# A change to a kernel

A Trainium2 kernel in raw Bass. Each change is traced through the code before it is run; then its result is given, and at the end why.

## The inputs

The reference program's inputs, by name, type and shape:

~~~text
x: float32 [4, 1024, 256]
ctx_2048: float32 [4, 77, 512]
mask_BxS2_ik0: int32 [4, 77]
L0_attn_Wq: float32 [256, 256]
L0_attn_bq: float32 [256]
L0_attn_Wk: float32 [256, 256]
L0_attn_bk: float32 [256]
L0_attn_Wv: float32 [256, 256]
L0_attn_bv: float32 [256]
L0_attn_Wo: float32 [256, 256]
L0_attn_bo: float32 [256]
L0_attn_ln_g: float32 [256]
L0_attn_ln_b: float32 [256]
L0_xattn_b: float32 [1]
L0_ffn_router_w: float32 [256, 8]
L0_ffn_up_w: float32 [8, 256, 1024]
L0_ffn_down_w: float32 [8, 1024, 256]
~~~

## The kernel

This version passes the check below. Parts that the changes do not touch are left out, as marked.

~~~python
from contextlib import ExitStack
import concourse.bass as bass
from concourse import mybir
F32 = mybir.dt.float32
F16 = mybir.dt.float16
BF16 = mybir.dt.bfloat16
I32 = mybir.dt.int32
# ... lines 8 to 14 stand in the diff
TB = N // P
NT = B * TB
LH, LD = 16, 16
HPC = P // LD
XH, XD = 8, 32
XPC = P // XD
KEYS = 77
CTX = 2 * C
EXP, TOPK, HID = 8, 4, 1024
HC = HID // P
SLOTS = 256
SB = SLOTS // P
# ... lines 27 to 30 left out
ROWS = B * N + TRASH
FLAT = XH * KEYS
FCH = -(-FLAT // P)
ROW = 2 * C + 2 * EXP
# ... lines 35 to 43 stand in the diff
TRANS_BATCH = 7 * TB
SMALL_SETUP = CC
SMALL_BATCH = CC + 2 + CC + 4 * TB
SPAN = [(c * P // KEYS, -(-min((c + 1) * P, FLAT) // KEYS)) for c in range(FCH)]
SPAN_MAX = max(b - a for a, b in SPAN)
SEGMENTS = [(c, max(c * P, h * KEYS) - c * P, h, max(c * P, h * KEYS) - h * KEYS,
             min((c + 1) * P, (h + 1) * KEYS) - max(c * P, h * KEYS))
            for c in range(FCH) for h in range(*SPAN[c])]
# ... lines 52 to 60 left out
def layer_kernel(nc, x, ctx, mask, Wq, bq, Wk, bk, Wv, bv, Wo, bo, ln_g, ln_b, xb, router, up, down, out):
    rows = nc.dram_tensor("token_rows", [ROWS, ROW // 2], F32, kind="Internal").ap()
    acc = nc.dram_tensor("token_sums", [ROWS, C], F32, kind="Internal").ap()
    with ExitStack() as all_:
        def keep(name, shape, dt):
            return all_.enter_context(nc.sbuf_tensor(name, shape, dt))
        k = {
            "wu": keep("w_up", [P, EXP, 2, CC, HID], F16),
            "wd": keep("w_down", [P, EXP, 2, HC, C], F16),
# ... lines 70 to 88 left out
def attention(nc, k, rows, acc, x, ctx, mask, Wq, bq, Wk, bk, Wv, bv, Wo, bo, ln_g, ln_b, xb, router, up, down):
    st = ExitStack()
    with st:
        def sb(name, shape, dt=F32):
            return st.enter_context(nc.sbuf_tensor(name, shape, dt))
        def ps(name, shape, dt=F32):
            return st.enter_context(nc.psum_tensor(name, shape, dt))
        def sem(name):
            return st.enter_context(nc.semaphore(name))
# ... lines 98 to 104 left out
        W8 = sb("W8", [P, 2048])
# ... lines 106 to 115 left out
        vx = sb("vx", [P, FCH, SPAN_MAX, XD + 1])
# ... lines 117 to 121 left out
        pT = sb("pT", [P, 2, FCH, P])
# ... lines 123 to 140 left out
        le = sb("le", [P, TB, EXP])
        both = pr[:, :, :, :].rearrange("p r h k -> p (r h k)")[:, 0:2 * TB * EXP * EXP].rearrange(
            "p (r t e j) -> p r t e j", r=2, t=TB, e=EXP)
        cmpa, cmpb = both[:, 0], both[:, 1]
# ... lines 145 to 151 stand in the diff
        wsc = sb("wsc", [P, 1])
        trans = [ps(f"trans{i}", [P, 4, P]) for i in range(2)]
        small = [ps(f"small{i}", [P, 512]) for i in range(2)]
        big = [ps(f"big{i}", [P, 1024]) for i in range(2)]
# ... lines 156 to 158 left out
        setup_loaded, setup_loaded2 = sem("setup_loaded"), sem("setup_loaded2")
        consts, zeros_ready = sem("consts"), sem("zeros_ready")
        x_loaded, ctx_loaded, mask_loaded, w_loaded = sem("x_loaded"), sem("ctx_loaded"), sem("mask_loaded"), sem("w_loaded")
        rows_stored, acc_stored = sem("rows_stored"), sem("acc_stored")
        trans_ready, trans_copied = sem("trans_ready"), sem("trans_copied")
        small_ready, small_free = sem("small_ready"), sem("small_free")
        lnbb_ready, woT_ready = sem("lnbb_ready"), sem("woT_ready")
        vx_loaded, mask_ready, pool_step = sem("vx_loaded"), sem("mask_ready"), sem("pool_step")
        qkv_ready, qk_ready, v_ready = sem("qkv_ready"), sem("qk_ready"), sem("v_ready")
        qm_ready, qs_ready, qe_ready, kmx_ready = sem("qm_ready"), sem("qs_ready"), sem("qe_ready"), sem("kmx_ready")
        km2_ready, kdiag_ready, ks_ready, ke_ready = sem("km2_ready"), sem("kdiag_ready"), sem("ks_ready"), sem("ke_ready")
        rst_ready = sem("rst_ready")
        rden_ready, o_ready = sem("rden_ready"), sem("o_ready")
        xc_ready = sem("xc_ready")
        stat_ready, mv_ready, ve_ready, rstd_ready = sem("stat_ready"), sem("mv_ready"), sem("ve_ready"), sem("rstd_ready")
        z_ready, x1_ready = sem("z_ready"), sem("x1_ready")
        lg_ready, xm_ready, xmb_ready, s_ready, p_ready = sem("lg_ready"), sem("xm_ready"), sem("xmb_ready"), sem("s_ready"), sem("p_ready")
# ... lines 176 to 183 stand in the diff
        acc_out = acc[0:B * N, :].rearrange("(b t p) c -> b p t c", p=P, t=TB)
        up_in = up.rearrange("e (c p) h -> e p c h", p=P)
        down_in = down.rearrange("e (c p) d -> e p c d", p=P)
        def lone(eng):
            eng.sem_inc(passed[eng], 1)
        def one(ap, b):
            a = ap[bass.ds(b, 1)]
# ... lines 191 to 195 left out
        def _(sp):
            for w, mat in enumerate((Wq, Wk, Wv, Wo)):
                sp.dma_start(w_nat[:, w, :, :], mat.rearrange("(o p) c -> p o c", p=P)).then_inc(setup_loaded, 16)
            for w, vec in enumerate((bq, bk, bv)):
                sp.dma_start(bias[:, w * C:(w + 1) * C], vec.partition_broadcast(P)).then_inc(setup_loaded2, 16)
            sp.dma_start(cvec[:, :], bo.partition_broadcast(P)).then_inc(setup_loaded2, 16)
            sp.dma_start(bcol[:, :], xb.partition_broadcast(P)).then_inc(setup_loaded2, 16)
            sp.dma_start(gb[:, 0, :], ln_g.rearrange("(c p) -> p c", p=P), allow_slow_non_contiguous=True).then_inc(setup_loaded2, 16)
            sp.dma_start(gb[:, 1, :], ln_b.rearrange("(c p) -> p c", p=P), allow_slow_non_contiguous=True).then_inc(setup_loaded2, 16)
            sp.dma_start(rw[:, :, :], router.rearrange("(c p) e -> p c e", p=P)).then_inc(setup_loaded2, 16)
            sp.dma_start(ctx_sb[:, :], ctx[0, :, 0:C]).then_inc(ctx_loaded, 16)
            sp.dma_start(mint[:, :], mask[0:1, :]).then_inc(mask_loaded, 16)
            sp.dma_start(W8[:, :].rearrange("p (c h) -> p c h", c=CC), up_in[0]).then_inc(w_loaded, 16)
            def load_values(of_batch):
                for c, p, h, key, n in SEGMENTS:
                    sp.dma_start(vx[p:p + n, c, h - SPAN[c][0], 0:XD], of_batch[key:key + n, C + h * XD:C + (h + 1) * XD]).then_inc(vx_loaded, 16)
            sp.wait_ge(consts, CONST_STEPS)
            load_values(ctx[0])
            sp.wait_ge(zeros_ready, 2)
            for j in range(SB):
                sp.dma_start(rows[B * N + j * P:B * N + (j + 1) * P, :], zero16).then_inc(rows_stored, 16)
                sp.dma_start(acc[B * N + j * P:B * N + (j + 1) * P, :], zero32).then_inc(acc_stored, 16)
# ... lines 218 to 224 stand in the diff
            def store(b):
                sp.wait_ge(x2_ready, TB * b + TB)
                sp.dma_start(acc_out[b] if isinstance(b, int) else one(acc_out, b), Q[:, :, :]).then_inc(acc_stored, 16)
                sp.wait_ge(hi_ready, TB * b + TB)
                sp.wait_ge(lo_ready, TB * b + TB)
                sp.wait_ge(gates_ready, b + 1)
# ... lines 231 to 243 stand in the diff
                next_piece(B - 1, q)
            store(B - 1)
            sp.wait_ge(acc_stored, 16 * (SB + B))
            sp.wait_ge(rows_stored, 16 * (SB + B))
        @block.gpsimd
        def _(pool):
            steps = [0]
            def done(ins):
                steps[0] += 1
                ins.then_inc(consts, 1)
                pool.wait_ge(consts, steps[0])
            done(pool.memset(ident[:, :], 0.0))
            done(pool.affine_select(out=ident[:, :], in_=ident[:, :], compare_op=ALU.not_equal, fill=1.0,
                                    base=0, pattern=[[-1, P]], channel_multiplier=1))
            done(pool.memset(ones[:, :], 1.0))
# ... lines 259 to 264 stand in the diff
            for c, (h0, h1) in enumerate(SPAN):
                col = vx[:, c, 0:h1 - h0, XD]
                done(pool.memset(col, 1.0))
                done(pool.affine_select(out=col, in_=col, compare_op=ALU.is_ge, fill=0.0, base=c * P - h0 * KEYS,
# ... lines 269 to 276 left out
                                        base=d - 1, pattern=[[d, heads]], channel_multiplier=-1))
            for c in range(CC):
                done(pool.tensor_copy(state[:, c, P:P + HPC], bsel[:, :]))
            done(pool.memset(lower[:, :, :], 1.0))
# ... lines 281 to 290 stand in the diff
                lone(pool)
                pool.tensor_scalar(ve[:, kind, i:i + 1], mv[:, kind, i, 1:2], LN_EPS, None, ALU.add).then_inc(ve_ready, 1)
                pool.wait_ge(ve_ready, n)
                pool.tensor_tensor(rstd[:, kind, i:i + 1], ve[:, kind, i:i + 1], nhalf[:, 0:1], ALU.pow).then_inc(rstd_ready, 1)
            with pool.Fori(0, B) as b:
                pool.wait_ge(mask_loaded, 16 * b + 16)
                lone(pool)
                pool.tensor_scalar(mrow[:, :], mint[:, :], -1.0, 1.0, ALU.mult, ALU.add).then_inc(pool_step, 1)
                pool.wait_ge(pool_step, 1 + b)
                lone(pool)
                for h in range(XPC):
                    ins = pool.tensor_scalar(mbf[:, h, :], mrow[:, :], MASKED, None, ALU.mult)
                ins.then_inc(mask_ready, 1)
                for i in range(TB):
                    if i == 0:
# ... lines 306 to 319 stand in the diff
                        pool.tensor_tensor(Q[:, i, :].rearrange("p (c d) -> p c d", c=CC), Q[:, i, :].rearrange("p (c d) -> p c d", c=CC),
# ... lines 321 to 326 stand in the diff
                for o in range(CC):
                    use = w * CC + o
                    act.wait_ge(trans_ready, use + 1)
                    dst = wqkv[:, :, w * C + o * P:w * C + (o + 1) * P] if w < 3 else woT[:, :, o * P:(o + 1) * P]
                    act.activation(dst, trans[use % 2][:, 0:CC, :], ACT.Copy).then_inc(trans_copied, 1)
            def copy_stage(b, stage, i, scale=1.0):
                s = trans_use(stage, i)
                act.wait_ge(trans_ready, TRANS_SETUP + TRANS_BATCH * b + s + 1)
                act.activation(tT[:, i % 2, :, :], trans[s % 2][:, 0:CC, :], ACT.Copy, scale=scale).then_inc(trans_copied, 1)
            def copy_probs(b, part, j):
                s = 3 * TB + CROSS[part, j]
# ... lines 338 to 349 stand in the diff
                        copy_stage(b, 0, i)
# ... lines 351 to 357 stand in the diff
                        act.wait_ge(ks_ready, b + 1)
# ... lines 359 to 375 stand in the diff
                        copy_probs(b, "pb", i - 3)
                    if 2 <= i < TB + 2:
                        act.wait_ge(s_ready, TB * b + i - 1)
                        act.activation(pr[:, (i - 2) % 2, :, :], pr[:, (i - 2) % 2, :, :], ACT.Exp).then_inc(p_ready, 1)
                for i in range(TB):
                    copy_stage(b, 4, i)
                    act.activation(XR[:, i, 0:C], Q[:, i, :], ACT.Copy, scale=XSCALE).then_inc(hi_ready, 1)
# ... lines 383 to 385 left out
        def _(dve):
# ... lines 387 to 390 left out
            dve.wait_ge(consts, CONST_STEPS)
            for c in range(CC):
                dve.tensor_scalar(kdiag[:, c, :], ones[:, :], gb[:, 1, c:c + 1], None, ALU.mult).then_inc(lnbb_ready, 1)
            for c in range(CC):
                dve.wait_ge(small_ready, c + 1)
# ... lines 396 to 409 stand in the diff
                dve.tensor_copy(at, wcl[:, :])
# ... lines 411 to 422 stand in the diff
                dve.wait_ge(stat_ready, n + 1)
                lone(dve)
                dve.bn_aggr(mv[:, kind, i, :], stat[:, i % 2, :]).then_inc(mv_ready, 1)
            def norm(b, kind, i, tile, ready):
                dve.wait_ge(rstd_ready, 3 * TB * b + TB * kind + i + 1)
                dve.tensor_scalar(tile, tile, mv[:, kind, i, 0:1], rstd[:, kind, i:i + 1], ALU.subtract, ALU.mult).then_inc(ready, 1)
            with dve.Fori(0, B) as b:
                for c in range(CC):
                    kt = small_wait(b, c)
                    dve.tensor_tensor(kbd[:, c, :, :], kt[:, 0:KEYS].unsqueeze(1).to_broadcast([P, XPC, KEYS]),
                                      hsel[:, :].unsqueeze(2).to_broadcast([P, XPC, KEYS]), ALU.mult).then_inc(small_free, 1)
                dve.wait_ge(rows_stored, 16 * (SB + b))
# ... lines 435 to 444 stand in the diff
                    dve.tensor_tensor(K[:, i, :], src[:, C:2 * C], bias[:, C:2 * C], ALU.add).then_inc(qk_ready, 1)
                    dve.tensor_tensor(V[:, i, :, 0:P], src[:, 2 * C:3 * C].rearrange("p (c d) -> p c d", c=CC),
                                      bias[:, 2 * C:3 * C].rearrange("p (c d) -> p c d", c=CC), ALU.add).then_inc(v_ready, 1)
                    q3 = Q[:, i, :].rearrange("p (h d) -> p h d", h=LH)
                    dve.wait_ge(qk_ready, 2 * n + 2)
                    dve.tensor_reduce(qm[:, i % 2, :], q3, AX_X, ALU.max).then_inc(qm_ready, 1)
                    if i == 0:
                        dve.tensor_copy(kmx[:, :], K[:, 0, :]).then_inc(kmx_ready, 1)
                    else:
                        dve.wait_ge(kmx_ready, n)
# ... lines 455 to 462 stand in the diff
                for c in range(CC):
                    dve.tensor_scalar(kdiag[:, c, :], ident[:, :], km2[:, c:c + 1], None, ALU.mult).then_inc(kdiag_ready, 1)
                kb = small_wait(b, CC + 1)
                for g in range(2):
# ... lines 467 to 473 stand in the diff
                    dve.wait_ge(rst_ready, CC * b + c + 1)
                    dve.scalar_tensor_tensor(out=state[:, c, 0:P].rearrange("p (h d) -> p h d", h=HPC),
                                             in0=sp_[:, 0:P].rearrange("p (h d) -> p h d", h=HPC), scalar=rst[:, c:c + 1],
                                             in1=bsel[:, :].unsqueeze(2).to_broadcast([P, HPC, LD]),
                                             op0=ALU.mult, op1=ALU.mult).then_inc(small_free, 1)
                for i in range(TB + 1):
                    if i < TB:
# ... lines 481 to 486 left out
                        dve.tensor_tensor(K[:, i, :].rearrange("p (c h d) -> p c h d", c=CC, h=HPC),
                                          o[:, :, 0:P].rearrange("p c (h d) -> p c h d", h=HPC),
                                          rd.unsqueeze(3).to_broadcast([P, CC, HPC, LD]), ALU.mult).then_inc(small_free, 1)
                        dve.wait_ge(small_free, SMALL_SETUP + SMALL_BATCH * b + s + 1)
# ... lines 491 to 503 stand in the diff
                        dve.wait_ge(xc_ready, n + 1)
                        dve.tensor_tensor(V[:, i, :, 0:P], y[:, 0:C].rearrange("p (c d) -> p c d", c=CC),
                                          X[:, i, :].rearrange("p (c d) -> p c d", c=CC), ALU.add).then_inc(small_free, 1)
                        dve.wait_ge(small_free, SMALL_SETUP + SMALL_BATCH * b + 2 * CC + 2 + TB + i + 1)
                        stats_src = V[:, i, :, 0:P]
                        dve.bn_stats(stat[:, i % 2, :], stats_src).then_inc(stat_ready, 1)
                        dve.wait_ge(stat_ready, 3 * TB * b + TB + i + 1)
                        lone(dve)
                        dve.bn_aggr(mv[:, 1, i, :], stat[:, i % 2, :]).then_inc(mv_ready, 1)
# ... lines 513 to 524 stand in the diff
                        dve.wait_ge(lg_ready, n + 1)
                        dve.tensor_reduce(xm[:, i % 2, :], lg, AX_X, ALU.max).then_inc(xm_ready, 1)
                        dve.wait_ge(xm_ready, n + 1)
                        dve.tensor_scalar(xmb[:, i % 2, :], xm[:, i % 2, :], bcol[:, 0:1], None, ALU.add).then_inc(xmb_ready, 1)
                        dve.wait_ge(xmb_ready, n + 1)
                        dve.scalar_tensor_tensor(out=pr[:, i % 2, :, :], in0=lg, scalar=bcol[:, 0:1],
                                                 in1=xmb[:, i % 2, :].unsqueeze(2).to_broadcast([P, XH, KEYS]),
                                                 op0=ALU.add, op1=ALU.subtract).then_inc(s_ready, 1)
                    j = i - 3
                    if j >= 0:
# ... lines 535 to 539 left out
                        dve.tensor_tensor(Q[:, j, :].rearrange("p (h d) -> p h d", h=XH), o[:, :, 0:XD],
                                          xr8[:, j % 2, :].unsqueeze(2).to_broadcast([P, XH, XD]), ALU.mult).then_inc(small_free, 1)
# ... lines 542 to 550 left out
                for i in range(TB):
                    n = TB * b + i
                    dve.wait_ge(hi_ready, n + 1)
                    dve.scalar_tensor_tensor(out=XR[:, i, C:2 * C], in0=Q[:, i, :], scalar=XSCALE, in1=XR[:, i, 0:C],
                                             op0=ALU.mult, op1=ALU.subtract).then_inc(lo_ready, 1)
# ... lines 556 to 562 left out
                dve.tensor_reduce(lm[:, :], L[:, :, :], AX_X, ALU.max).then_inc(route_step, 1)
# ... lines 564 to 566 left out
                dve.tensor_tensor(le[:, :, :], L[:, :, :], lm[:, :].unsqueeze(2).to_broadcast([P, TB, EXP]), ALU.subtract).then_inc(le_shift, 1)
                dve.wait_ge(route_step, r0 + 3)
                dve.tensor_tensor(cmpb[:, :, :, :], cmpb[:, :, :, :], lower[:, :, :].unsqueeze(1).to_broadcast([P, TB, EXP, EXP]), ALU.mult).then_inc(route_step, 1)
                dve.wait_ge(route_step, r0 + 4)
                dve.tensor_tensor(cmpa[:, :, :, :], cmpa[:, :, :, :], cmpb[:, :, :, :], ALU.add).then_inc(route_step, 1)
                dve.wait_ge(route_step, r0 + 5)
                dve.tensor_reduce(rk[:, :, :], cmpa[:, :, :, :], AX_X, ALU.add).then_inc(route_step, 1)
                dve.wait_ge(route_step, r0 + 6)
                dve.tensor_copy(k["rank"][:, :, bass.ds(TB * b, TB)].rearrange("p e t -> p t e"), rk[:, :, :])
                dve.wait_ge(le_ready, b + 1)
                dve.scalar_tensor_tensor(out=le[:, :, :], in0=rk[:, :, :], scalar=float(TOPK), in1=le[:, :, :],
                                         op0=ALU.is_lt, op1=ALU.mult).then_inc(route_step, 1)
                dve.wait_ge(route_step, r0 + 7)
                dve.tensor_reduce(gsum[:, 0, :], le[:, :, :], AX_X, ALU.add).then_inc(route_step, 1)
# ... lines 581 to 583 left out
                dve.tensor_tensor(XR[:, :, 2 * C:ROW].bitcast(F32), le[:, :, :],
                                  gsum[:, 1, :].unsqueeze(2).to_broadcast([P, TB, EXP]), ALU.mult).then_inc(gates_ready, 1)
        @block.tensor
        def _(pe):
            pe.wait_ge(consts, CONST_STEPS)
# ... lines 589 to 604 left out
            with pe.Fori(0, B) as b:
# ... lines 606 to 643 left out
                for c in range(CC):
                    dst = small_slot(CC + 2 + c)
                    for i in range(TB):
                        if c == 0 and i % 4 == 0:
                            pe.wait_ge(ke_ready, 2 * b + i // 4 + 1)
                        ins = pe.matmul(dst[:, 0:P + 1], K[:, i, c * P:(c + 1) * P], V[:, i, c, :], start=(i == 0), stop=(i == TB - 1))
                    ins.then_inc(small_ready, 1)
                for i in range(TB + 1):
# ... lines 652 to 654 left out
                    if i >= 1:
# ... lines 656 to 659 left out
                        dst = small_slot(2 * CC + 2 + j)
                        for c in range(CC):
                            ins = pe.matmul(dst[:, c * (P + HPC):(c + 1) * (P + HPC)], qT[:, c, :], state[:, c, :], start=True, stop=True)
                        ins.then_inc(small_ready, 1)
                for i in range(TB + 1):
# ... lines 665 to 667 left out
                    if i >= 1:
# ... lines 669 to 672 left out
                        dst = small_slot(2 * CC + 2 + TB + j)
                        for c in range(CC):
                            ins = pe.matmul(dst[:, 0:C], zT[:, c, :], woT[:, c, :], start=(c == 0), stop=(c == CC - 1))
# ... lines 676 to 679 left out
                for i in range(TB + 4):
# ... lines 681 to 684 left out
                    if 0 <= j < TB:
                        pe.wait_ge(p_ready, TB * b + j + 1)
                        flat = pr[:, j % 2, :, :].rearrange("p h k -> p (h k)")
                        for part, chunks in (("pa", range(4)), ("pb", range(4, FCH))):
                            s = 3 * TB + CROSS[part, j]
# ... lines 690 to 695 left out
                    if 0 <= j < TB:
# ... lines 697 to 699 left out
                        for c in range(CC):
                            dst = big[j % 2][:, LOGIT0 + c * XPC * KEYS:LOGIT0 + (c + 1) * XPC * KEYS]
                            pe.matmul(dst, x1T[:, c, :], kbd[:, c, :, :].rearrange("p h k -> p (h k)"), start=True, stop=False)
                            ins = pe.matmul(dst, one16[:, :], mbf[:, :, :].rearrange("p h k -> p (h k)"), start=False, stop=True)
                        ins.then_inc(lg_ready, 1)
                    j = i - 4
                    if 0 <= j < TB:
                        pe.wait_ge(trans_copied, TRANS_SETUP + TRANS_BATCH * b + 3 * TB + CROSS["pb", j] + 1)
                        dst = small_slot(2 * CC + 2 + 2 * TB + j)
                        for c, (h0, h1) in enumerate(SPAN):
                            n = min(P, FLAT - c * P)
                            ins = pe.matmul(dst[:, h0 * (XD + 1):h1 * (XD + 1)], pT[0:n, j % 2, c, :],
                                            vx[0:n, c, 0:h1 - h0, :].rearrange("p h d -> p (h d)"),
                                            start=(c == 0), stop=(c == FCH - 1), skip_group_check=True)
                        ins.then_inc(small_ready, 1)
                for i in range(TB + 1):
# ... lines 716 to 718 left out
                    if i >= 1:
                        j = i - 1
                        x2T = copied(4, j)
                        dst = small_slot(2 * CC + 2 + 3 * TB + j)
                        for c in range(CC):
                            ins = pe.matmul(dst[:, 0:EXP], x2T[:, c, :], rw[:, c, :], start=(c == 0), stop=(c == CC - 1))
                        ins.then_inc(small_ready, 1)
def routing(nc, k):
    st = ExitStack()
    with st:
        def sb(name, shape, dt=F32):
            return st.enter_context(nc.sbuf_tensor(name, shape, dt))
        def sem(name):
            return st.enter_context(nc.semaphore(name))
        PER = N * B // SLOTS
        HALF = NT // 2
        rank, ones, ident = k["rank"], k["ones"], k["ident"]
        chosen = sb("chosen", [P, EXP, NT])
        before = sb("before", [P, P])
# ... lines 738 to 771 left out
        fac = sb("fac", [P, 3, EXP])
# ... lines 773 to 775 left out
        made, dve_step, chosen_ready, counts_ready = sem("made"), sem("dve_step"), sem("chosen_ready"), sem("counts_ready")
        hot_ready, table_step = sem("hot_ready"), sem("table_step")
# ... lines 778 to 782 left out
            def done(ins):
                n[0] += 1
                ins.then_inc(made, 1)
                pool.wait_ge(made, n[0])
# ... lines 787 to 802 left out
        def _(dve):
            n = [0]
            def done(ins):
                n[0] += 1
                ins.then_inc(dve_step, 1)
                dve.wait_ge(dve_step, n[0])
# ... lines 809 to 812 left out
            done(dve.tensor_scalar(steps256[:, :], iof[:, 0:PER], float(SLOTS), None, ALU.mult))
# ... lines 814 to 817 left out
            done(dve.tensor_tensor_scan(flat(incl), flat(reset), total, 0.0, ALU.mult, ALU.add))
            done(dve.tensor_tensor(cmpt[:, :, :], incl[:, :, NT - 1:NT].to_broadcast([P, EXP, PER]),
                                   steps256[:, :].unsqueeze(1).to_broadcast([P, EXP, PER]), ALU.is_gt))
            done(dve.tensor_reduce(tiles[:, :], cmpt[:, :, :], AX_X, ALU.add))
            done(dve.tensor_tensor_scan(endt[:, :], ones[:, 0:EXP], tiles[:, :], 0.0, ALU.mult, ALU.add))
            done(dve.tensor_tensor(start[:, :], endt[:, :], tiles[:, :], ALU.subtract))
            done(dve.tensor_tensor(flat(pos), flat(incl), total, ALU.subtract))
            done(dve.tensor_tensor(flat(pos), flat(pos), prefix, ALU.add))
            done(dve.tensor_scalar(start[:, :], start[:, :], float(SLOTS), None, ALU.mult))
            done(dve.tensor_tensor(pos[:, :, :], pos[:, :, :], start[:, :].unsqueeze(2).to_broadcast([P, EXP, NT]), ALU.add))
            for j in range(TOPK):
                done(dve.scalar_tensor_tensor(out=picked[:, :, :].rearrange("p t e -> p e t"), in0=rank[:, :, :], scalar=float(j),
                                              in1=pos[:, :, :], op0=ALU.is_equal, op1=ALU.mult))
                done(dve.tensor_reduce(posk[:, j, :], picked[:, :, :], AX_X, ALU.add))
# ... lines 832 to 837 left out
            for h in range(2):
                for j in range(TOPK):
                    for t in range(HALF):
# ... lines 841 to 844 left out
                        dve.tensor_scalar(hi_hot[:, q % RING, :], io16[:, :], hif[:, j, T:T + 1], val[:, t:t + 1],
                                          ALU.is_equal, ALU.mult).then_inc(hot_ready, 1)
# ... lines 847 to 849 left out
            done(dve.tensor_reduce(te[:, :], cmpe[:, :, :], AX_X, ALU.add))
            done(dve.tensor_scalar(te[:, :], te[:, :], float(EXP - 1), None, ALU.min))
            done(dve.tensor_copy(k["tile_expert"][:, :], te[:, :]))
            done(dve.tensor_tensor(hot[:, :, :], te[:, :].unsqueeze(2).to_broadcast([P, ETILES, EXP]),
                                   eiof[:, :].unsqueeze(1).to_broadcast([P, ETILES, EXP]), ALU.is_equal))
            done(dve.reciprocal(inv[:, :], k["wpow"][:, :]))
# ... lines 856 to 863 stand in the diff
                done(dve.tensor_reduce(dst[:, :], tmp[:, :, :], AX_X, ALU.add))
            done(dve.tensor_tensor(k["pick"][:, :, :], hot[:, :, :], fac[:, 2, :].unsqueeze(1).to_broadcast([P, ETILES, EXP]), ALU.mult))
            dve.wait_ge(table_step, TOPK * NT)
            done(dve.tensor_scalar(late[:, :], table[1][:, 0:EBLOCKS], 0.0, float(HALF * P), ALU.is_gt, ALU.mult))
            done(dve.tensor_tensor(late[:, :], table[1][:, 0:EBLOCKS], late[:, :], ALU.add))
            done(dve.tensor_tensor(token[:, :], table[0][:, 0:EBLOCKS], late[:, :], ALU.add))
            done(dve.scalar_tensor_tensor(out=empty[:, :], in0=token[:, :], scalar=0.0, in1=pad[:, :], op0=ALU.is_equal, op1=ALU.mult))
            done(dve.scalar_tensor_tensor(out=k["slot_row"][:, :], in0=token[:, :], scalar=-1.0, in1=empty[:, :], op0=ALU.add, op1=ALU.add))
        @block.tensor
        def _(pe):
# ... lines 874 to 878 left out
            for q in range(TOPK * NT):
                half, at = divmod(q, TOPK * HALF)
                pe.wait_ge(hot_ready, 2 * q + 2)
                pe.matmul(table[half][:, 0:EBLOCKS], lo_hot[:, q % RING, :], hi_hot[:, q % RING, :],
                          start=(at == 0), stop=(at == TOPK * HALF - 1)).then_inc(table_step, 1)
def experts(nc, k, rows, acc):
    st = ExitStack()
    with st:
        def sb(name, shape, dt=F32):
            return st.enter_context(nc.sbuf_tensor(name, shape, dt))
        def ps(name, shape, dt=F32):
            return st.enter_context(nc.psum_tensor(name, shape, dt))
        def sem(name):
            return st.enter_context(nc.semaphore(name))
# ... lines 893 to 906 left out
        xg_loaded = [sem(f"xg_loaded{i}") for i in range(2)]
        y_added = [sem(f"y_added{i}") for i in range(2)]
        xt_ready, xt_copied, up_ready, gelu_ready = sem("xt_ready"), sem("xt_copied"), sem("up_ready"), sem("gelu_ready")
        hh_ready, hl_ready, down_ready, y_ready = sem("hh_ready"), sem("hl_ready"), sem("down_ready"), sem("y_ready")
        gather_rows_ready, add_rows_ready = sem("gather_rows_ready"), sem("add_rows_ready")
        gp_ready, gate_ready, table_loaded = sem("gp_ready"), sem("gate_ready"), sem("warm_ready")
        passed = {e: sem(f"tiles_passed_{i}") for i, e in enumerate((nc.gpsimd, nc.scalar))}
        block = st.enter_context(nc.Block())
        def lone(eng):
            eng.sem_inc(passed[eng], 1)
        @block.gpsimd
        def _(pool):
            def slot_rows(dst, t, ready):
                at = t * SB
                src = k["slot_row"][:, bass.ds(at, SB)] if not isinstance(at, int) else k["slot_row"][:, at:at + SB]
                lone(pool)
                pool.tensor_copy(dst, src).then_inc(ready, 1)
                pool.wait_ge(ready, t + 1)
                lone(pool)
            def gather(t, par, half):
                slot_rows(gather_rows[:, par, :], t, gather_rows_ready)
                for j in range(SB):
                    pool.indirect_dma_start(xg[:, par, j, :], None, rows,
                                            bass.IndirectOffsetOnAxis(ap=gather_rows[:, par, j:j + 1], axis=0)
                                            ).then_inc(xg_loaded[par], 16)
            def add(t, par, half):
                for j in range(SB):
                    pool.indirect_dma_start(acc, bass.IndirectOffsetOnAxis(ap=add_rows[:, par, j:j + 1], axis=0),
                                            y[:, par, j, :], None, compute_op=ALU.add).then_inc(y_added[par], 16)
# ... lines 936 to 940 left out
            def result(t, par, half, prior):
# ... lines 942 to 945 left out
                lone(pool)
                add(t, par, half)
# ... lines 948 to 963 left out
        def _(pe):
# ... lines 965 to 972 left out
            def up_products(t, par, half, e, prior=True):
                pe.wait_ge(xt_copied, t + 1)
                w = k["wu"][:, bass.ds(e, 1), :, :, :].rearrange("p e s c h -> p (e s) c h")
# ... lines 976 to 987 left out
            def down_products(t, par, half, e, prior=True):
                pe.wait_ge(hl_ready, PAIRS * (t + 1))
                w = k["wd"][:, bass.ds(e, 1), :, :, :].rearrange("p e s c d -> p (e s) c d")
# ... lines 991 to 1000 left out
            def expert_of(t):
                at = k["tile_expert"][0:1, bass.ds(t, 1)] if not isinstance(t, int) else k["tile_expert"][0:1, t:t + 1]
                return pe.value_load(at, min_val=0, max_val=EXP - 1)
# ... lines 1004 to 1022 left out
        def _(act):
            act.activation(warm[:, :], k["nhalf"][:, 0:1], ACT.Gelu_apprx_tanh).then_inc(table_loaded, 1)
            def gelus(t, par, half, prior=True):
                sc = k["up_scale"][:, bass.ds(t, 1)] if not isinstance(t, int) else k["up_scale"][:, t:t + 1]
                for p in range(PAIRS):
# ... lines 1028 to 1030 left out
                    lone(act)
                    act.activation(h[:, p, :], psu[p][:, :], ACT.Gelu_apprx_tanh, scale=sc).then_inc(gelu_ready, 1)
            def results(t, par, half, prior=True):
# ... lines 1034 to 1037 left out
                lone(act)
                for j in range(SB):
                    g = t * SB + j
                    scale = gate[:, bass.ds(g, 1)] if not isinstance(g, int) else gate[:, g:g + 1]
                    act.activation(y[:, par, j, :], psy[par][:, j, :], ACT.Copy, scale=scale).then_inc(y_ready, 1)
# ... lines 1043 to 1058 left out
        def _(dve):
            def take_rows(t, par, half, prior=True):
# ... lines 1061 to 1064 left out
                pick = k["pick"][:, bass.ds(t, 1), :] if not isinstance(t, int) else k["pick"][:, t:t + 1, :]
                dve.tensor_tensor(gp[:, par, :, :], xg[:, par, :, C:ROW // 2], pick.to_broadcast([P, SB, EXP]),
                                  ALU.mult).then_inc(gp_ready, 1)
                dve.wait_ge(gp_ready, t + 1)
                at = t * SB
                dst = gate[:, bass.ds(at, SB)] if not isinstance(at, int) else gate[:, at:at + SB]
                dve.tensor_reduce(dst, gp[:, par, :, :], AX_X, ALU.add).then_inc(gate_ready, 1)
            def halves(t, par, half, prior=True):
                sc = k["h_scale"][:, bass.ds(t, 1)] if not isinstance(t, int) else k["h_scale"][:, t:t + 1]
                if prior:
                    dve.wait_ge(down_ready, SB * (t - 1))
                for p in range(PAIRS):
# ... lines 1077 to 1079 left out
                    dve.tensor_scalar(hi, h[:, p, :], sc, None, ALU.mult).then_inc(hh_ready, 1)
                    dve.wait_ge(hh_ready, PAIRS * t + (p + 1))
                    dve.scalar_tensor_tensor(out=lo, in0=h[:, p, :], scalar=sc, in1=hi, op0=ALU.mult, op1=ALU.subtract).then_inc(hl_ready, 1)
# ... lines 1083 to 1095 left out
def last_norm(nc, k, acc, out):
    st = ExitStack()
    with st:
        def sem(name):
            return st.enter_context(nc.semaphore(name))
# ... lines 1101 to 1107 left out
        loaded = [sem(f"loaded{g}") for g in range(GROUPS)]
        stats_ready, mv_ready, var_ready, rstd_ready, normed, stored = (
            sem("fstats_ready"), sem("fmv_ready"), sem("fvar_ready"), sem("frstd_ready"), sem("normed"), sem("stored"))
# ... lines 1111 to 1114 left out
        def _(sp):
            for g in range(GROUPS):
                sp.dma_start(s[:, g * G:(g + 1) * G, :], a[:, g * G:(g + 1) * G, :]).then_inc(loaded[g], 16)
            for g in range(GROUPS):
                sp.wait_ge(normed, (g + 1) * G)
                sp.dma_start(o[g], s[:, g * G:(g + 1) * G, :]).then_inc(stored, 16)
            sp.wait_ge(stored, 16 * GROUPS)
        @block.vector
        def _(dve):
            for t in range(NT + 3):
# ... lines 1125 to 1130 left out
                if t >= 3:
                    i = t - 3
                    dve.wait_ge(rstd_ready, i + 1)
                    dve.tensor_scalar(s[:, i, :], s[:, i, :], mv[:, i, 0:1], rstd[:, i:i + 1], ALU.subtract, ALU.mult).then_inc(normed, 1)
        @block.gpsimd
        def _(pool):
            for t in range(NT):
                pool.wait_ge(mv_ready, t + 1)
                pool.tensor_scalar(var[:, t:t + 1], mv[:, t, 1:2], LN_EPS, None, ALU.add).then_inc(var_ready, 1)
                pool.wait_ge(var_ready, t + 1)
                pool.tensor_tensor(rstd[:, t:t + 1], var[:, t:t + 1], k["nhalf"][:, 0:1], ALU.pow).then_inc(rstd_ready, 1)
# ... lines 1142 to 1145 left out
def kernel(**inputs):
# ... lines 1147 to 1152 left out
    for name in _INS:
        a = _np.ascontiguousarray(inputs[name])
        arrays[f"in_{name}_dram"] = a
        args.append(nc.dram_tensor(f"in_{name}_dram", a.shape, _mybir.dt.from_np(a.dtype), kind="ExternalInput").ap())
    for i, (shape, dtype) in enumerate(_OUTS):
        dt = _mybir.dt.from_np(_np.dtype(dtype))
        args.append(nc.dram_tensor(f"out_{i}_dram", shape, dt, kind="ExternalOutput").ap())
# ... lines 1160 to 1162 left out
~~~

## The check

Each version is built for the chip and then run in the instruction-level simulator with its race detector on. The run must end, and the outputs must be finite and agree with the reference within bounds. A version can fail by a data race, a semaphore race, a deadlock, NaN or inf, wrong values, a read of memory that it has not written, or a refusal by the build. The simulator fills memory that was never written with NaN and refuses most reads of bytes that still belong to an earlier tile. The race detector takes semaphore waits and drains, with what follows from them, as order. Queue order serves between TensorE's matmuls and transposes, except in the row-tile case below; on another engine it does not order a compute instruction's write after an earlier compute instruction's read, whatever the distance. It also counts as data races, when nothing orders them, two engines on one PSUM bank and 32-partition quadrant, reads included; two matmuls from different row tiles of one tiling mode into one bank and quadrant; and two Pool instructions in which different Q7 cores both read or both write the same 16 partitions, the cores being counted from each operand's start partition. A wait on an engine's compute instruction covers its earlier compute instructions. Most reads of SBUF or PSUM bytes last written under another tensor's name are refused, padding included.

## Change 1, to the kernel above

~~~diff
--- before.py
+++ after.py
@@ -8,7 +8,7 @@
 ALU = mybir.AluOpType
 ACT = mybir.ActivationFunctionType
 AX_X = mybir.AxisListType.X
-ABSMAX = bass.bass_isa.ReduceOp.absmax
+SUM = bass.bass_isa.ReduceOp.add
 P = 128
 B, N, C = 4, 1024, 256
 CC = C // P
@@ -35,9 +35,11 @@
 LN_EPS = 1e-5
 MASKED = -1e30
 XSCALE = 64.0
-WTARGET = 64.0
+WTARGET = 2.0 ** 14
+HTARGET = 2.0 ** 10
+LOWS = 4
 LOGIT0 = 1024 - 512 - XPC * KEYS
-CONST_STEPS = 17 + 3 * FCH
+CONST_STEPS = 18 + 3 * FCH
 PIECES = 4
 EXPONENT = 0x7F800000
 TRANS_SETUP = 4 * CC
@@ -145,7 +147,9 @@
         lower = sb("lower", [P, EXP, EXP])
         rk = sb("rk", [P, TB, EXP])
         gsum = sb("gsum", [P, 2, TB])
-        wmx = sb("wmx", [P, 1])
+        wsq = sb("wsq", [P, 1])
+        wnorm = sb("wnorm", [P, 1])
+        phalf = sb("phalf", [P, 1])
         wall = sb("wall", [P, 1])
         wcl = sb("wcl", [P, 1])
         wrp = sb("wrp", [P, 1])
@@ -176,8 +180,8 @@
         xr8_ready, r2_ready, x2_ready = sem("xr8_ready"), sem("r2_ready"), sem("x2_ready")
         hi_ready, lo_ready = sem("hi_ready"), sem("lo_ready")
         L_ready, route_step, le_shift, le_ready, gates_ready = sem("L_ready"), sem("route_step"), sem("le_shift"), sem("le_ready"), sem("gates_ready")
-        wmx_ready, wall_ready, wstep, wsc_ready, whi_ready, w_split = (
-            sem("wmx_ready"), sem("wall_ready"), sem("wstep"), sem("wsc_ready"), sem("whi_ready"), sem("w_split"))
+        wsq_ready, wall_ready, wnorm_ready, wstep, wsc_ready, whi_ready, w_split = (
+            sem("wsq_ready"), sem("wall_ready"), sem("wnorm_ready"), sem("wstep"), sem("wsc_ready"), sem("whi_ready"), sem("w_split"))
         passed = {e: sem(f"passed_{i}") for i, e in enumerate((nc.gpsimd, nc.scalar, nc.vector))}
         x_in = x.rearrange("b (t p) c -> b p t c", p=P)
         rows_out = rows[0:B * N, :].rearrange("(b t p) r -> b p t r", p=P, t=TB)
@@ -218,7 +222,7 @@
             sp.wait_ge(trans_ready, TRANS_SETUP)
             sp.dma_start(X[:, :, :], x_in[0]).then_inc(x_loaded, 16)
             def next_piece(b, q):
-                sp.wait_ge(w_split, PIECES * b + (q + 1))
+                sp.wait_ge(w_split, LOWS * (PIECES * b + (q + 1)))
                 e, src = 2 * b + (q + 1) // 2, (up_in, down_in)[(q + 1) % 2]
                 piece = one(src, e) if not isinstance(e, int) else src[e]
                 sp.dma_start(W8[:, :].rearrange("p (c h) -> p c h", c=piece.shape[1]), piece).then_inc(w_loaded, 16)
@@ -231,13 +235,15 @@
                 sp.dma_start(rows_out[b] if isinstance(b, int) else one(rows_out, b),
                              KZ[:, :].rearrange("p (t r) -> p t r", t=TB)).then_inc(rows_stored, 16)
             with sp.Fori(0, B - 1) as b:
-                for q in range(PIECES):
+                for q in range(2):
                     next_piece(b, q)
                 sp.wait_ge(small_free, SMALL_SETUP + SMALL_BATCH * b + 2 * CC + 2 + 2 * TB)
                 sp.dma_start(X[:, :, :], one(x_in, b + 1)).then_inc(x_loaded, 16)
                 sp.dma_start(ctx_sb[:, :], one(ctx, b + 1)[:, 0:C]).then_inc(ctx_loaded, 16)
                 sp.wait_ge(mask_ready, b + 1)
                 sp.dma_start(mint[:, :], mask[bass.ds(b + 1, 1), :]).then_inc(mask_loaded, 16)
+                next_piece(b, 2)
+                next_piece(b, 3)
                 store(b)
                 load_values(one(ctx, b + 1))
             for q in range(PIECES - 1):
@@ -259,6 +265,7 @@
             pool.memset(zero16, 0.0).then_inc(zeros_ready, 1)
             pool.memset(zero32, 0.0).then_inc(zeros_ready, 1)
             done(pool.memset(nhalf[:, :], -0.5))
+            done(pool.memset(phalf[:, :], 0.5))
             done(pool.memset(one16[:, :], 1.0))
             done(pool.memset(V[:, :, :, P:P + 1], 1.0))
             done(pool.memset(vx[:, :, :, :], 0.0))
@@ -281,10 +288,21 @@
             done(pool.affine_select(out=lower[:, :, :], in_=lower[:, :, :], compare_op=ALU.is_gt, fill=0.0,
                                     base=0, pattern=[[1, EXP], [-1, EXP]], channel_multiplier=0))
             assert steps[0] == CONST_STEPS
-            def all_max(b, q):
-                pool.wait_ge(wmx_ready, PIECES * b + (q + 1))
+            def piece_norm(b, q):
+                pool.wait_ge(wsq_ready, PIECES * b + (q + 1))
                 lone(pool)
-                pool.partition_all_reduce(wall[:, :], wmx[:, :], P, ABSMAX).then_inc(wall_ready, 1)
+                pool.partition_all_reduce(wall[:, :], wsq[:, :], P, SUM).then_inc(wall_ready, 1)
+                pool.wait_ge(wall_ready, PIECES * b + (q + 1))
+                pool.tensor_tensor(wnorm[:, :], wall[:, :], phalf[:, :], ALU.pow).then_inc(wnorm_ready, 1)
+            def split_low(b, q, part):
+                wt = (k["wu"], k["wd"])[q % 2]
+                at = wt[:, bass.ds(2 * b + q // 2, 1), :, :, :].rearrange("p e s c h -> p s (e c h)")
+                n = 2048 // LOWS
+                if part == 0:
+                    pool.wait_ge(whi_ready, PIECES * b + q + 1)
+                lone(pool)
+                pool.tensor_tensor(at[:, 1, part * n:(part + 1) * n], W8[:, part * n:(part + 1) * n],
+                                   at[:, 0, part * n:(part + 1) * n], ALU.subtract).then_inc(w_split, 1)
             def inverse_deviation(b, kind, i):
                 n = 3 * TB * b + TB * kind + i + 1
                 pool.wait_ge(mv_ready, n)
@@ -306,14 +324,21 @@
                         pool.wait_ge(small_free, SMALL_SETUP)
                     pool.wait_ge(trans_ready, TRANS_SETUP + TRANS_BATCH * b + i + 1)
                     pool.tensor_tensor(X[:, i, :], X[:, i, :], cvec[:, :], ALU.add).then_inc(xc_ready, 1)
-                    if i in (0, 6):
-                        all_max(b, i // 6)
+                    if i == 2:
+                        piece_norm(b, 0)
+                    if i >= TB - LOWS:
+                        split_low(b, 0, i - (TB - LOWS))
                 for kind in (0, 1):
+                    if kind == 0:
+                        piece_norm(b, 1)
                     for i in range(TB):
-                        if kind == 1 and i == 0:
-                            all_max(b, 2)
                         inverse_deviation(b, kind, i)
-                all_max(b, 3)
+                        if kind == 0 and i >= TB - LOWS:
+                            split_low(b, 1, i - (TB - LOWS))
+                        if kind == 1 and i == 2:
+                            piece_norm(b, 2)
+                for part in range(LOWS):
+                    split_low(b, 2, part)
                 for i in range(TB + 1):
                     if i < TB:
                         pool.wait_ge(small_free, SMALL_SETUP + SMALL_BATCH * b + 2 * CC + 2 + 2 * TB + i + 1)
@@ -321,6 +346,10 @@
                                            V[:, i, :, 0:P], ALU.add).then_inc(r2_ready, 1)
                     if i >= 1:
                         inverse_deviation(b, 2, i - 1)
+                    if i == 3:
+                        piece_norm(b, 3)
+                for part in range(LOWS):
+                    split_low(b, 3, part)
         @block.scalar
         def _(act):
             for w in range(4):
@@ -338,12 +367,18 @@
                 act.wait_ge(trans_ready, TRANS_SETUP + TRANS_BATCH * b + s + 1)
                 rows_, at, n = (P, 0, 4) if part == "pa" else (FLAT - 4 * P, 4, 1)
                 act.activation(pT[0:rows_, j % 2, at:at + n, :], trans[s % 2][0:rows_, 0:n, :], ACT.Copy).then_inc(trans_copied, 1)
+            def high_place(b, q):
+                wt = (k["wu"], k["wd"])[q % 2]
+                return wt[:, bass.ds(2 * b + q // 2, 1), 0, :, :].rearrange("p e c h -> p (e c h)")
+            def square_sum(b, q):
+                act.wait_ge(w_loaded, 16 * (PIECES * b + q + 1))
+                lone(act)
+                act.activation(high_place(b, q).bitcast(BF16), W8[:, :], ACT.Square, accum_out=wsq[:, 0:1]).then_inc(wsq_ready, 1)
             def split_high(b, q):
                 act.wait_ge(wsc_ready, PIECES * b + (q + 1))
-                wt = (k["wu"], k["wd"])[q % 2]
-                dst = wt[:, bass.ds(2 * b + q // 2, 1), 0, :, :].rearrange("p e c h -> p (e c h)")
                 lone(act)
-                act.activation(dst, W8[:, :], ACT.Copy, scale=wsc[:, 0:1]).then_inc(whi_ready, 1)
+                act.activation(high_place(b, q), W8[:, :], ACT.Copy, scale=wsc[:, 0:1])
+                act.activation(W8[:, :], W8[:, :], ACT.Copy, scale=wsc[:, 0:1]).then_inc(whi_ready, 1)
             with act.Fori(0, B) as b:
                 for i in range(TB + 2):
                     if i < TB:
@@ -351,7 +386,9 @@
                     if i >= 2:
                         act.wait_ge(qs_ready, TB * b + i - 1)
                         act.activation(Q[:, i - 2, :], Q[:, i - 2, :], ACT.Exp).then_inc(qe_ready, 1)
-                    if i == 3:
+                    if i == 1:
+                        square_sum(b, 0)
+                    if i == 5:
                         split_high(b, 0)
                 for g in range(2):
                     if g == 0:
@@ -359,17 +396,23 @@
                     else:
                         act.wait_ge(small_free, SMALL_SETUP + SMALL_BATCH * b + CC + 2)
                     act.activation(K[:, g * 4:g * 4 + 4, :], K[:, g * 4:g * 4 + 4, :], ACT.Exp).then_inc(ke_ready, 1)
-                split_high(b, 1)
+                square_sum(b, 1)
                 for i in range(TB):
                     copy_stage(b, 1, i)
+                    if i == 4:
+                        split_high(b, 1)
                 for i in range(TB):
                     copy_stage(b, 2, i)
-                    if i == 4:
+                    if i == 2:
+                        square_sum(b, 2)
+                    if i == TB - 1:
                         split_high(b, 2)
                 for i in range(TB + 4):
                     if i < TB:
                         copy_stage(b, 3, i, XD ** -0.5)
-                    if i == 5:
+                    if i == 6:
+                        square_sum(b, 3)
+                    if i == 10:
                         split_high(b, 3)
                     if 0 <= i - 3 < TB:
                         copy_probs(b, "pa", i - 3)
@@ -396,14 +439,11 @@
                 dve.tensor_tensor(cvec[:, c * P:(c + 1) * P], small[c][:, 0:P], cvec[:, c * P:(c + 1) * P], ALU.add).then_inc(small_free, 1)
             for c in range(CC):
                 dve.tensor_scalar(woT[:, c, :], woT[:, c, :], gb[:, 0, c:c + 1], None, ALU.mult).then_inc(woT_ready, 1)
-            def abs_max(b, q):
-                dve.wait_ge(w_loaded, 16 * (PIECES * b + q + 1))
-                dve.tensor_reduce(wmx[:, :], W8[:, :], AX_X, ALU.max, apply_absolute_value=True).then_inc(wmx_ready, 1)
             def scale(b, q):
                 n = PIECES * b + q
                 at = k["wpow"][:, bass.ds(n, 1)]
-                dve.wait_ge(wall_ready, n + 1)
-                dve.tensor_scalar(wcl[:, :], wall[:, :], 1e-30, None, ALU.max).then_inc(wstep, 1)
+                dve.wait_ge(wnorm_ready, n + 1)
+                dve.tensor_scalar(wcl[:, :], wnorm[:, :], 1e-18, None, ALU.max).then_inc(wstep, 1)
                 dve.wait_ge(wstep, 3 * n + 1)
                 dve.tensor_scalar(wcl[:, :].bitcast(I32), wcl[:, :].bitcast(I32), EXPONENT, None, ALU.bitwise_and).then_inc(wstep, 1)
                 dve.wait_ge(wstep, 3 * n + 2)
@@ -411,12 +451,6 @@
                 dve.reciprocal(wrp[:, :], wcl[:, :]).then_inc(wstep, 1)
                 dve.wait_ge(wstep, 3 * n + 3)
                 dve.tensor_scalar(wsc[:, :], wrp[:, :], WTARGET, None, ALU.mult).then_inc(wsc_ready, 1)
-            def split_low(b, q):
-                wt = (k["wu"], k["wd"])[q % 2]
-                at = wt[:, bass.ds(2 * b + q // 2, 1), :, :, :].rearrange("p e s c h -> p s (e c h)")
-                dve.wait_ge(whi_ready, PIECES * b + q + 1)
-                dve.scalar_tensor_tensor(out=at[:, 1, :], in0=W8[:, :], scalar=wsc[:, 0:1], in1=at[:, 0, :],
-                                         op0=ALU.mult, op1=ALU.subtract).then_inc(w_split, 1)
             def stats(b, kind, i, src):
                 n = 3 * TB * b + TB * kind + i
                 dve.bn_stats(stat[:, i % 2, :], src).then_inc(stat_ready, 1)
@@ -435,10 +469,6 @@
                 dve.wait_ge(acc_stored, 16 * (SB + b))
                 for i in range(TB):
                     n = TB * b + i
-                    if i in (0, 6):
-                        abs_max(b, i // 6)
-                    if i == 3:
-                        split_low(b, 0)
                     src = big[i % 2]
                     dve.wait_ge(qkv_ready, n + 1)
                     dve.tensor_tensor(Q[:, i, :], src[:, 0:C], bias[:, 0:C], ALU.add).then_inc(qk_ready, 1)
@@ -455,8 +485,8 @@
                         dve.tensor_tensor(kmx[:, :], kmx[:, :], K[:, i, :], ALU.max).then_inc(kmx_ready, 1)
                     dve.wait_ge(qm_ready, n + 1)
                     dve.tensor_tensor(q3, q3, qm[:, i % 2, :].unsqueeze(2).to_broadcast([P, LH, LD]), ALU.subtract).then_inc(qs_ready, 1)
-                    if i in (1, 7):
-                        scale(b, i // 6)
+                    if i == 3:
+                        scale(b, 0)
                 km = small_wait(b, CC)
                 dve.tensor_reduce(km2[:, :], km[:, 0:C].rearrange("p (c t) -> p c t", c=CC), AX_X, ALU.max).then_inc(small_free, 1)
                 dve.wait_ge(small_free, SMALL_SETUP + SMALL_BATCH * b + CC + 1)
@@ -467,7 +497,6 @@
                     dve.tensor_tensor(K[:, 4 * g:4 * g + 4, :], K[:, 4 * g:4 * g + 4, :],
                                       kb[:, 0:C].unsqueeze(1).to_broadcast([P, 4, C]), ALU.subtract
                                       ).then_inc((ks_ready, small_free)[g], 1)
-                split_low(b, 1)
                 for c in range(CC):
                     sp_ = small_wait(b, CC + 2 + c)
                     dve.reciprocal(rst[:, c:c + 1], sp_[:, P:P + 1]).then_inc(rst_ready, 1)
@@ -491,13 +520,11 @@
                         stats(b, 0, i, K[:, i, :])
                     if i >= 1:
                         norm(b, 0, i - 1, K[:, i - 1, :], z_ready)
+                    if i == 2:
+                        scale(b, 1)
                 for i in range(TB + 1):
-                    if i == 0:
-                        abs_max(b, 2)
-                    if i == 2:
+                    if i == 6:
                         scale(b, 2)
-                    if i == 5:
-                        split_low(b, 2)
                     if i < TB:
                         n = TB * b + i
                         y = small_wait(b, 2 * CC + 2 + TB + i)
@@ -513,12 +540,8 @@
                     if i >= 1:
                         norm(b, 1, i - 1, V[:, i - 1, :, 0:P], x1_ready)
                 for i in range(TB + 3):
-                    if i == 1:
-                        abs_max(b, 3)
-                    if i == 3:
+                    if i == TB + 1:
                         scale(b, 3)
-                    if i == 6:
-                        split_low(b, 3)
                     if i < TB:
                         n = TB * b + i
                         lg = big[i % 2][:, LOGIT0:LOGIT0 + XH * KEYS].rearrange("p (h k) -> p h k", h=XH)
@@ -856,8 +879,8 @@
             wp = k["wpow"][:, :].rearrange("p (e m) -> p e m", m=2)
             iv = inv[:, :].rearrange("p (e m) -> p e m", m=2)
             done(dve.tensor_scalar(fac[:, 0, :], wp[:, :, 0], 1.0 / (XSCALE * WTARGET), None, ALU.mult))
-            done(dve.tensor_scalar(fac[:, 1, :], iv[:, :, 0], WTARGET, None, ALU.mult))
-            done(dve.scalar_tensor_tensor(out=fac[:, 2, :], in0=wp[:, :, 0], scalar=1.0 / (WTARGET * WTARGET),
+            done(dve.tensor_scalar(fac[:, 1, :], iv[:, :, 0], HTARGET, None, ALU.mult))
+            done(dve.scalar_tensor_tensor(out=fac[:, 2, :], in0=wp[:, :, 0], scalar=1.0 / (HTARGET * WTARGET),
                                           in1=wp[:, :, 1], op0=ALU.mult, op1=ALU.mult))
             for f, dst in ((0, k["up_scale"]), (1, k["h_scale"])):
                 done(dve.tensor_tensor(tmp[:, :, :], hot[:, :, :], fac[:, f, :].unsqueeze(1).to_broadcast([P, ETILES, EXP]), ALU.mult))
~~~

### Trace

1. The hunks, in order.
 - Constants: ABSMAX becomes SUM, WTARGET becomes 2^14, HTARGET and LOWS=4 are new, CONST_STEPS gains 1.
 - SBUF: `wmx` gives way to `wsq`, `wnorm` and `phalf`, each [P,1].
 - Semaphores: `wsq_ready` and `wnorm_ready` arrive.
 - SP: `next_piece` waits for 4 increments per piece, and pieces q=2,3 are requested after the X, ctx and mask loads.
 - Pool: one more memset, `piece_norm` (reduce, then pow), and `split_low` in four parts with new placements.
 - ACT: `square_sum` is added, and `split_high` becomes two activations, the second writing W8 in place.
 - DVE: `abs_max` and `split_low` are removed, `scale` reads `wnorm` and moves.
 - Routing: the factors use HTARGET.

2. Constants. Is CONST_STEPS matched? One `done(pool.memset(phalf...))` is added and 17 becomes 18. They agree, and `phalf` is written before any `piece_norm`.

3. SP counts. Does `w_split >= 4*(4b+q+1)` match? Each `split_low` part adds 1, so a piece adds 4. At b=0, q=0 the wait is 4; at b=3, q=2 it is 60 of the final 64. Both are reachable.

4. Cycle through the first piece at b=0. ACT i=1 runs `square_sum(0)` once w_loaded is 16. Pool i=2 then meets `wsq_ready >= 1`, reduces, and adds 1 to `wnorm_ready`. DVE at the end of i=3 waits for `wnorm_ready >= 1`. ACT i=5 waits for `wsc_ready >= 1`. Pool i=4 waits for `whi_ready >= 1`. None of these waits leads back to a later Pool `xc_ready`, because that one is consumed in the output-projection stage. It closes.

5. Piece 1. ACT squares it before copy stage 1, having w_loaded 32, which SP gives after w_split 4 (Pool i=4..7). Pool norms it before kind 0. DVE scales it at i=2 of the kind-0 loop, after `stats` i=2 and `norm` i=1, which need only Pool's early deviations. ACT splits at i=4 of stage 1, Pool at kind 0 i=4..7. No cycle appears.

6. Piece 2. ACT i=2 of stage 2 waits for w_loaded 48, behind w_split 8 from Pool kind 0. Pool norms it at kind 1 i=2, DVE scales at i=6, ACT splits at i=7, and Pool subtracts after kind 1. Transposes for stage 2 depend on z, which is already reachable. It closes.

7. Piece 3. Its load needs w_split 12, and in the loop SP first waits for small_free through the projection stage and then mask_ready; neither needs piece 3. ACT i=6 squares, Pool i=3 norms, DVE i=9 scales, ACT i=10 splits. Could Pool i=3 block ACT i=6? ACT i=6 wants earlier probabilities and DVE i=4 results, and DVE does not wait on piece 3 before i=9. It closes for the printed waits. Some PE lines are left out.

8. Bytes of the square output. `high_place(b, q).bitcast(BF16)` writes the high half of one expert inside `w_up` or `w_down`, 2048 two-byte elements, the same size as F16. Does the later F16 write race it? `split_high` waits for `wsc_ready`, which follows `wnorm_ready`, which follows `wsq_ready` of that square. That pair is ordered, and the tensor name is unchanged.

9. The [P,1] temporaries. `wall` is written by the reduce, waited for, then read by pow. For the next piece, `wsq` is rewritten by ACT only after w_loaded, which follows w_split, which follows whi, wsc, wnorm and the read of `wsq`. The same chain orders `wnorm`, `wcl` and `wsc` reuse. Operand legality: Pool touches only SBUF here, and all these operands start at partition 0, so each Q7 core keeps its own 16 partitions.

10. Magnitudes. The norm bounds every element, and masking to the exponent gives a power p with norm < 2p. Scaled elements are therefore below 2·2^14 = 32768, inside fp16. The floor 1e-18 replaces 1e-30 after a root. The factors divide by XSCALE·WTARGET, multiply by HTARGET, and divide by HTARGET·WTARGET, which is consistent. No bad value follows.

11. The W8 accesses inside `split_high`. The lines are
 `act.activation(high_place(b, q), W8[:, :], ACT.Copy, scale=wsc[:, 0:1])`
 `act.activation(W8[:, :], W8[:, :], ACT.Copy, scale=wsc[:, 0:1]).then_inc(whi_ready, 1)`
 The first reads all 2048 columns of W8 on 128 partitions. The second writes those same 2048 columns. What stands between them? No wait_ge, no drain, and no increment on the first activation that anything could wait for. `lone(act)` stands ahead of both, and it only increments `passed`.

12. Does ACT queue order serve? The Trainium skill's PSUM page calls the ScalarE queue strict FIFO, and its ScalarE page measures back-to-back ACTIVATEs overlapping by about 93 ns, so issue order is not completion order. The stated check does not let queue order on an engine other than TensorE order a write after an earlier read. The pair is therefore an unordered write after read.

13. Could an outer wait order it? `wsc_ready >= 4b+q+1` precedes both. `whi_ready` is signalled by the second, and covers the first only for Pool, which waits afterwards. At b=0, q=0 ACT issues both with wsc_ready at 1; a middle trip (b=1, q=2, wait for 7) and the last (b=3, q=3, wait for 16) are identical. All 16 pieces have the pair.

14. Other W8 neighbours. `square_sum` reads W8 and the in-place write follows through wsq, wnorm and wsc, so it is ordered. The Pool subtraction waits for `whi_ready`, for part 0 and so for the later parts. The SP reload waits for all four `w_split` increments. Only the adjacent ACT pair lacks an edge.

15. Weighing. The counts, slot reuse, magnitudes and wait chains hold in the printed lines. The pair in step 11 occurs on every schedule, first at b=0, i=5 on ACT, before any output. The values might well come out right on the array, yet the race detector should report the in-place W8 write against the preceding read. The forecast is a data race.

Verdict before the run: it fails with a data race (chance of passing: 9 in 100).

### Result

The version passed the check.

## Why change 1 passed

A near version deadlocked:

~~~text
DeadlockException: Deadlock detected!
simulate(): machine quiescent with 13 timeline(s) still parked — deadlock:
  Core 0: PE waits for ACT, ACT waits for SP, SP waits for PL, PL waits for DVE, DVE waits for PE.
  The program has branches, so an instruction said to be still to come may never run.
  Core 0: PE is stuck at I-2512 (Matmult, kernel.py:633): trans_copied (Sem111) is 45 and must be >= 46. ACT I-812 (Activation, kernel.py:364) adds 1 on each pass of its loop, and ACT is stuck in that loop at I-1067; 55 more instructions would add to it.
[cut]
~~~

From that version to this one:

~~~diff
--- before.py
+++ after.py
@@ -338,4 +338,6 @@
                         if kind == 1 and i == 2:
                             piece_norm(b, 2)
+                for part in range(LOWS):
+                    split_low(b, 2, part)
                 for i in range(TB + 1):
                     if i < TB:
@@ -345,7 +347,5 @@
                     if i >= 1:
                         inverse_deviation(b, 2, i - 1)
-                    if i < LOWS:
-                        split_low(b, 2, i)
-                    if i == LOWS + 1:
+                    if i == 3:
                         piece_norm(b, 3)
                 for part in range(LOWS):
~~~

The place most easily broken is the loading of the last weight piece. ACT runs `square_sum(b, 3)` at i == 6, ahead of that trip's `copy_probs`. It waits for `w_loaded` 64 at b = 0, and SP issues that load only after `w_split` reaches `LOWS` * 3 = 12.

This version runs all four `split_low(b, 2, part)` calls before Pool's last loop. They need `whi_ready` 3, which ACT gives at the end of stage 2, so nothing in cross attention stands before the load.

The near version ran part i inside that loop, after Pool's `small_free` wait for attention output i. Part 3 needs output 3, hence the copied probabilities of block 3, which ACT makes at i = 6 after `square_sum`. That is the printed cycle PE, ACT, SP, PL, DVE.

The count fits: 8 setup copies, 24 for three stages, 7 stage-3 copies and 6 probability copies give 45, and PE needs 46. The deciding rule comes from the code: each engine's program blocks at its waits.

Moving `piece_norm(b, 3)` to i == 3 is also safe, since DVE needs its result only at i == TB + 1 and output 3 comes at DVE i = 6.

The trace in hindsight. The forecast was wrong. Steps 11 to 13 made `act.activation(W8[:, :], W8[:, :], ACT.Copy, scale=wsc[:, 0:1])` after the read of W8 a certain race. The missing wait is real, and the stated check says ACT queue order does not order such a write, but the run reported nothing. The check's wording and the result disagree here.

Likely, since no message explains it, the matching patterns matter: the second activation itself reads the same elements of W8 that it overwrites. The Trainium skill's overlap of about 93 ns does not show that a write passes an earlier read. Step 12 turned it into that, and step 15 and the verdict ranked the report as nearly certain. The pass settles nothing about this pair on the chip.

Step 7 asked about Pool i=3 and ACT i=6 but answered only through earlier probabilities and DVE. It did not name what closes the question: the four `split_low(b, 2, part)` calls before the loop release the load that `square_sum(b, 3)` needs.

To carry over. When work on a shared staging buffer moves between engines, trace each reload through the engine that frees it and check that the freeing instruction stands before any wait that needs the reload's consumer. An in-place activation right behind an activation reading the same elements in the same order is a doubt here, not a certain report.
